# A change to a kernel

A Trainium2 kernel in raw Bass. Each change is traced through the code before it is run; then its result is given, and at the end why.

## The inputs

From the reference program:

~~~python
kernel_name = 'mk_flamingo_gated_d2_seqx_r4_5f97be'
~~~

The reference program's inputs, by name, type and shape:

~~~text
x: float32 [1, 2048, 256]
ctx_2048: float32 [1, 1601, 512]
mask_BxS2_if0: int32 [1, 1601]
g_xattn: float32 [2]
g_ffn: float32 [2]
L0_xattn_W_in: float32 [256, 256]
L0_xattn_b_in: float32 [256]
L0_xattn_g_res: float32 [256]
L0_xattn_g_init: float32 [512]
L0_ffn_base_w: float32 [256, 256]
L0_ffn_base_b: float32 [256]
L0_ffn_lora_A: float32 [256, 8]
L0_ffn_lora_B: float32 [8, 8, 256]
L0_ffn_router_w: float32 [8, 256]
L0_ffn_router_b: float32 [8]
L1_xattn_w_qkv: float32 [768, 256]
L1_xattn_w_proj: float32 [256, 256]
L1_xattn_b_proj: float32 [256]
L1_ffn_expert_weights: float32 [2048, 2]
L1_ffn_expert_indices: int32 [2048, 2]
L1_ffn_w1_A: float32 [512, 256]
L1_ffn_w1_B: float32 [512, 1024]
L1_ffn_w2_A: float32 [512, 1024]
L1_ffn_w2_B: float32 [512, 256]
~~~

## The kernel

This version passes the check below. Parts that the changes do not touch are left out, as marked.

~~~python
import math
from contextlib import ExitStack
import numpy as np
import concourse.bass as bass
from concourse import mybir
F32 = mybir.dt.float32
BF16 = mybir.dt.bfloat16
I32 = mybir.dt.int32
U32 = mybir.dt.uint32
ALU = mybir.AluOpType
ACT = mybir.ActivationFunctionType
AX = mybir.AxisListType.X
P = 128
T, C = 2048, 256
CC = C // P
NT = T // P
U = 4
NC = 1601
CT = -(-NC // P)
TAIL = NC - (CT - 1) * P
HEADS, D = 16, 16
G = 4
NG = HEADS // G
QB = 512
NQ = T // QB
KEYS = T + NC
KT = NT + CT
KPAD = KT * P
CH = 512
NCH = -(-KEYS // CH)
SLOTS = 6
K_RUNS = ((0, 3), (0, 2), (0, 1))
Q_RUNS = ((0, 3), (1, 2), (2, 1))
K_LOADS, Q_LOADS = len(K_RUNS), SLOTS
SR = SLOTS * D
E, RK, FF = 8, 64, 1024
NF = FF // P
NP = E // 2
R8 = 8
LN_EPS = 1e-5
PR = 3
C_ID, C_TRI, C_ONE, C_L0, C_L1, C_EC = 0, P, 2 * P, 3 * P, 4 * P, 5 * P
C_ALL = C_EC + NP
def width(c):
    return min(CH, KEYS - c * CH)
def rows(kt):
    return P if kt < KT - 1 else TAIL
def build(nc, a, out):
# ... lines 49 to 51 left out
    qd = nc.dram_tensor("q_parts", (3 * D, HEADS, T), BF16)
    kd = nc.dram_tensor("k_parts", (3 * D, HEADS, KPAD), BF16)
    depool = nc.dram_tensor("depool", (CT * P, C), F32)
    ctx = ExitStack()
    with ctx:
        def sb(name, shape, dtype=F32, stack=ctx):
            return stack.enter_context(nc.sbuf_tensor(name, shape, dtype))
        def sem(name):
            return ctx.enter_context(nc.semaphore(name))
        sc_ps = [ctx.enter_context(nc.psum_tensor(f"sc_ps{i}", [P, 2, 512], F32)) for i in range(2)]
        pv_ps = ctx.enter_context(nc.psum_tensor("pv_ps", [P, 512], F32))
        mx_ps = [ctx.enter_context(nc.psum_tensor(f"mx_ps{i}", [P, 512], F32)) for i in range(3)]
# ... lines 64 to 66 left out
        X = sb("X", [P, NT, C])
# ... lines 68 to 71 left out
        gates = sb("gates", [P, 4])
        gates_in = sb("gates_in", [P, 4])
        bn = sb("bn", [P, U, 6])
# ... lines 75 to 79 left out
        xs = [sb(f"xs{u}", [P, C]) for u in range(U)]
        hT = [sb(f"hT{u}", [P, CC, P]) for u in range(U)]
        tmp = [sb(f"tmp{u}", [P, C]) for u in range(U)]
        mvu = sb("mvu", [P, U, 2])
        xnew = [sb(f"xnew{u}", [P, C]) for u in range(U)]
        w_pr = sb("w_pr", [P, CC, C])
        b_pr = sb("b_pr", [P, C])
        attn = sb("attn", [P, NT, C])
        values = ExitStack()
        V = sb("V", [P, KT, C], F32, values)
# ... lines 90 to 92 left out
        tanh_done, sq_done = sem("tanh_done"), sem("sq_done")
        sqrt_in, sqrt_out = sem("sqrt_in"), sem("sqrt_out")
        cum_in, cum_mm, hot_ready, cnt_mm, cum2_in, cum2_mm, plug_ready = (sem(n) for n in (
            "cum_in", "cum_mm", "hot_ready", "cnt_mm", "cum2_in", "cum2_mm", "plug_ready"))
        u_ready, dep_mm, dep_ev, dep_out, gathered = (sem(n) for n in ("u_ready", "dep_mm", "dep_ev", "dep_out", "gathered"))
        ck_tr, ck_p0, ck_r1, ck_p1, ck_p2 = (sem(n) for n in ("ck_tr", "ck_p0", "ck_r1", "ck_p1", "ck_p2"))
        ck_out = sem("ck_out")
        ph = {}
        for n in "abce":
            for s in ("xs_ready", "xT_mm", "hT_ready", "out_mm"):
                ph[n, s] = sem(f"{n}_{s}")
        lg_ready, ex_ready, m64_ready, m64_tr, m64_ev, lora_mm = (sem(n) for n in (
            "lg_ready", "ex_ready", "m64_ready", "m64_tr", "m64_ev", "lora_mm"))
        c_p0, c_r1, c_p1, c_p2 = (sem(n) for n in ("c_p0", "c_r1", "c_p1", "c_p2"))
        qk_out = [sem(f"qk_out{b}") for b in range(NT // U)]
        km_in = [sem(f"km_in{c}") for c in range(NCH)]
        kx_in = [sem(f"kx_in{c}") for c in range(NCH)]
        q_in = [sem(f"q_in{i}") for i in range(NQ)]
        fill_done, vg_ready, qk_mm, exp_done, pv_mm, mx_mm, mx_red = (sem(n) for n in (
            "fill_done", "vg_ready", "qk_mm", "exp_done", "pv_mm", "mx_mm", "mx_red"))
        mst_ready, mrow_mm, mrow_ready, m_in, oT_ready, oT_tr, norm_done = (sem(n) for n in (
            "mst_ready", "mrow_mm", "mrow_ready", "m_in", "oT_ready", "oT_tr", "norm_done"))
        moe_w_in, tok_in, f_xs, f_tr, f_hT, s1_mm, u_ev, s2_mm, gelu_done, s3_mm, z_ready, y_mm, y_done, y_out = (
            sem(n) for n in ("moe_w_in", "tok_in", "f_xs", "f_tr", "f_hT", "s1_mm", "u_ev", "s2_mm",
# ... lines 117 to 147 left out
        gate = [sb(f"gate{u}", [P, R8], BF16, early) for u in range(U)]
# ... lines 149 to 151 left out
        PB = sb("PB", [P, 3, 4, T], BF16, later)
        CP = sb("CP", [P, 3, CC, CT * P], BF16, later)
        GB = sb("GB", [P, NT, C], F32, later)
# ... lines 155 to 157 left out
        CK = sb("CK", [P, CT, C], F32, early)
        UU = sb("UU", [P, CT, C], F32, early)
        sb("to_PB_end", [P, 3 * 4 * T // 2 - T - 2 * CT * C], F32, early)
        HOT = sb("HOT", [P, CT, T], BF16, early)
        early.close()
        att = ExitStack()
        KX = sb("KX", [P, G, KEYS], BF16, att)
        Vg = sb("Vg", [P, KT, G, 2 * D], F32, att)
        PX = [sb(f"PX{i}", [P, G, QB], F32, att) for i in range(PR)]
# ... lines 167 to 173 left out
        KM = sb("KM", [P, G, KEYS], BF16, att)
        QS = [sb(f"QS{i}", [P, G, QB], BF16, att) for i in range(NQ)]
# ... lines 176 to 185 left out
        XT = sb("XT", [P, CC, T], F32, moe)
        UT = sb("UT", [P, NP, QB], F32, moe)
        GE = [sb(f"GE{i}", [P, 2, QB], F32, moe) for i in range(2)]
        CB = sb("CB", [P, NP, QB], F32, moe)
        CB1 = sb("CB1", [P, QB], F32, moe)
        Z = sb("Z", [P, NP, QB], F32, moe)
# ... lines 192 to 194 left out
        def step_of(kt, i):
            if kt >= PR:
                return KT * i + kt - PR
            return KT * (i - 1) + max(k for k in range(KT) if k % PR == kt % PR)
        M_OPS = 4 * G * NCH
        FIRST = T // CH
        NARROW = NCH - 1
        M_ORDER = [(c, q) for c in [*range(FIRST, NARROW), *range(FIRST)] for q in range(4 * G)]
        for q in range(4 * G):
            M_ORDER.insert(8 + 7 * q, (NARROW, q))
        M_FREE = [M_ORDER.index((c, 4 * G - 1)) + 1 for c in range(NCH)]
        LEAD = 4
        def m_ops(kt):
            at = range(M_OPS * (kt + LEAD) // KT, M_OPS * (kt + 1 + LEAD) // KT)
            return [(1 + n // M_OPS, n % M_OPS) for n in at]
        NEGATE = KT - LEAD
        TURN = NEGATE + 1
# ... lines 212 to 218 left out
        def ring_bank(use):
            return mx_ps[ring_at[use] % 3]
        def taken(g, last_use):
            kind, qb, kt, k = last_use
            i = g * NQ + qb
            known = isinstance(g, int)
            if kind == "m":
                ahead, n = m_ops(kt)[k]
                if known and not 0 <= i + ahead < NG * NQ:
                    return None
                return mx_red, (i + ahead) * M_OPS + n + 1
            if kind == "out":
                return None if known and i < 1 else (norm_done, i)
            return None if known and not 0 <= i + 1 < NG * NQ else (mrow_ready, i + 2)
        def wait_ring(pe, g, use):
            at = ring_at[use] - 3
            while at > -len(ring):
                before = ring[at]
                got = before and taken(g if at >= 0 else g - 1, before)
                if got:
                    pe.wait_ge(*got)
                    return
                at -= 3
        XT_AT = [6, 12, 18, 24]
        DEP_PIECES = [slice(0, 5), slice(5, 9), slice(9, CT)]
        N_W = 11
        TOKB = [slice(4 * i, 4 * i + 4) for i in range(NQ)]
        BODIES = NT // U
        def all_parts_out(eng):
            for done in qk_out:
                eng.wait_ge(done, 16 * 6)
        LOOPED = BODIES - 2
        def tile(i, u, ahead):
            t = i * U + u + ahead
            if isinstance(i, int) and not 0 <= t < NT:
                return None
            return t, (u + ahead) % U
        def run_slots(eng, slot, enter=None, leave=None, mark=None):
            for u in range(-2, U):
                slot(-1, u)
            if mark:
                mark()
            with eng.Fori(0, LOOPED) as i:
                if enter:
                    enter(i)
                for u in range(U):
                    slot(i, u)
            if leave:
                leave()
            for i in range(LOOPED, BODIES):
                for u in range(U):
                    slot(i, u)
        @block.sync
        def _(sp):
# ... lines 273 to 289 left out
            def parts_out(i):
                sp.wait_ge(c_p2, i * U + U)
                tok = slice(i * QB, i * QB + QB)
                for s in range(3):
                    sp.dma_start(kd[D * s:D * s + D].rearrange("(c d) h t -> (d h) c t", c=CC)[:, :, tok], PB[:, s, CC:2 * CC, tok]).then_inc(qk_out[i], 16)
                    sp.dma_start(qd[D * s:D * s + D].rearrange("(c d) h t -> (d h) c t", c=CC)[:, :, tok], PB[:, s, 0:CC, tok]).then_inc(qk_out[i], 16)
            def load_q(g, qb):
                at = 0
                for part, n in Q_RUNS:
                    for _ in range(n):
                        src = qd[D * part:D * part + D, bass.ds(g * G, G), qb * QB:(qb + 1) * QB]
                        sp.dma_start(QS[qb][at:at + D, :, :], src).then_inc(q_in[qb], 16)
                        at += D
            def load_k(dst, done, g, c):
                cols = slice(c * CH, c * CH + width(c))
                at = 0
                for part, n in K_RUNS:
                    src = kd[D * part:D * (part + n), bass.ds(g * G, G), cols]
                    sp.dma_start(dst[at:at + n * D, :, cols], src).then_inc(done[c], 16)
                    at += n * D
            def load_m(j):
                sp.wait_ge(mrow_ready, j + 1)
                sp.dma_start(QS[(j if isinstance(j, int) else 0) % NQ][SR:SR + 3, :, :], mrow[:, :]).then_inc(m_in, 16)
# ... lines 313 to 329 left out
            def group(g, last):
                for qb in range(NQ):
                    i = g * NQ + qb
                    sp.wait_ge(qk_mm, i * 2 * KT + 1)
                    if not last or qb + 2 < NQ:
                        load_q(g + (qb + 2) // NQ, (qb + 2) % NQ)
                    if last and qb == NQ - 1:
                        continue
                    if qb == NQ - 2 and not last:
                        for c in sorted(range(NCH), key=lambda c: max(M_FREE[c], M_FREE[0])):
                            sp.wait_ge(mx_mm, (i + 1) * M_OPS + max(M_FREE[c], M_FREE[0]))
                            load_k(KM, km_in, g + 1, c)
                    if qb == NQ - 1:
                        for c in range(NCH - 2):
                            sp.wait_ge(qk_mm, i * 2 * KT + 2 * 4 * (c + 1))
                            load_k(KX, kx_in, g + 1, c)
                    sp.wait_ge(mrow_ready, i + 2)
                    sp.dma_start(QS[(qb + 1) % NQ][SR:SR + 3, :, :], mrow[:, :]).then_inc(m_in, 16)
                    if qb == NQ - 1:
                        for c in range(NCH - 2, NCH):
                            sp.wait_ge(qk_mm, i * 2 * KT + min(2 * 4 * (c + 1), 2 * KT))
                            load_k(KX, kx_in, g + 1, c)
# ... lines 352 to 354 left out
            group(NG - 1, True)
            sp.wait_ge(norm_done, NG * NQ)
            sp.dma_start(w1a[:, :, :], a["w1a"].rearrange("(c p) n -> p c n", p=P)).then_inc(moe_w_in, 16)
            for e in range(E):
# ... lines 359 to 389 left out
            def copy_v(g, c):
                n = min(4, KT - 4 * c)
                r = P if 4 * c + n < KT else TAIL
                src = V[0:r, 4 * c:4 * c + n, bass.ds(g * G * D, G * D)].rearrange("p k (h d) -> p k h d", h=G)
                pool.tensor_copy(Vg[0:r, 4 * c:4 * c + n, :, 0:D], src).then_inc(vg_ready, 1)
# ... lines 395 to 401 left out
        def _(act):
            act.dma_start(gates_in[:, 0:4], a["gates"].to_broadcast([P, 4])).then_inc(weights_in, 16)
            act.dma_start(w_in[:, :, :], a["w_in"].rearrange("(c p) n -> p c n", p=P)).then_inc(weights_in, 16)
            act.dma_start(w_b0[:, :, :], a["w_b0"].rearrange("(c p) n -> p c n", p=P)).then_inc(weights_in, 16)
            act.dma_start(w_lb[:, :], a["w_lb"]).then_inc(weights_in, 16)
            act.dma_start(b_in[:, :], a["b_in"].to_broadcast([P, C])).then_inc(weights_in, 16)
            act.dma_start(b_b0[:, :], a["b_b0"].to_broadcast([P, C])).then_inc(weights_in, 16)
            act.dma_start(b_pr[:, :], a["b_pr"].to_broadcast([P, C])).then_inc(weights_in, 16)
            act.dma_start(b_rt[:, :], a["b_rt"].to_broadcast([P, R8])).then_inc(weights_in, 16)
            act.dma_start(g_ini[:, :], a["g_ini"].to_broadcast([P, C])).then_inc(weights_in, 16)
            act.dma_start(g_res[:, :], a["g_res"]).then_inc(weights_in, 16)
            act.dma_start(bn[:, 0, :], a["consts"][:, 0:6]).then_inc(weights_in, 16)
            act.wait_ge(weights_in, 16 * N_W)
            act.activation(gates[:, :], gates_in[:, :], ACT.Tanh).then_inc(tanh_done, 1)
            act.wait_ge(ck_in, 32)
            for j in range(CT):
                act.activation(sq_junk[:, :], CK[:, j, :], ACT.Square, accum_out=ss[:, j:j + 1]).then_inc(sq_done, 1)
                act.wait_ge(sq_done, j + 1)
            def sqrt(dst, src, n):
                act.wait_ge(sqrt_in, n)
                act.activation(dst, src, ACT.Sqrt).then_inc(sqrt_out, 1)
            sqrt(crt[:, :], crs[:, :], 1)
            for k in range(2 * 4):
                blk, c = divmod(k, CC)
                n = min(4, CT - 4 * blk) * P
                cols = slice(blk * QB, blk * QB + n)
                act.wait_ge(ck_tr, k + 1)
                act.activation(CP[:, 0, c, cols], tr_bank[k % 4][:, 0:n], ACT.Copy).then_inc(ck_p0, 1)
                act.wait_ge(ck_r1, k + 1)
                act.activation(CP[:, 1, c, cols], rest[k % 4][:, 0:n], ACT.Copy).then_inc(ck_p1, 1)
            sqrt(lns[:, :], lnv[:, :], 2)
            sqrt(lns[:, :], lnv[:, :], 3)
            def slot_a(i, u):
                if at := tile(i, u, 4):
                    act.wait_ge(ph["a", "xT_mm"], at[0] + 1)
                    for c in range(CC):
                        ins = act.activation(hT[at[1]][:, c, :], tr_bank[at[1]][:, c * P:(c + 1) * P], ACT.Copy, scale=g_res[:, c:c + 1])
                    ins.then_inc(ph["a", "hT_ready"], 1)
            run_slots(act, slot_a)
            def copy_hT(n, at):
                if at:
                    t, u = at
                    act.wait_ge(ph[n, "xT_mm"], t + 1)
                    act.activation(hT[u][:, :, :].rearrange("p c t -> p (c t)"), tr_bank[u][:, 0:C], ACT.Copy).then_inc(ph[n, "hT_ready"], 1)
            sqrt(lns[:, :], lnv[:, :], 4)
            def slot_b(i, u):
                if at := tile(i, u, 3):
                    t, w = at
                    act.wait_ge(lg_ready, t + 1)
                    act.activation(ex[w][:, :], lg[w][:, :], ACT.Exp, accum_out=esum[w][:, :]).then_inc(ex_ready, 1)
                if at := tile(i, u, 2):
                    t, w = at
                    act.wait_ge(m64_tr, t + 1)
                    act.activation(m64T[w][:, :], tr_bank[w][0:RK, C:C + P], ACT.Copy, scale=2.0).then_inc(m64_ev, 1)
                copy_hT("b", tile(i, u, 5))
            run_slots(act, slot_b)
            sqrt(lns[:, :], lnv[:, :], 5)
            def slot_c(i, u):
                if at := tile(i, u, 1):
                    t, w = at
                    act.wait_ge(ph["c", "out_mm"], t + 1)
                    act.activation(PB[:, 0, :, bass.ds(t * P, P)], out_bank[w].rearrange("p (k t) -> p k t", k=4), ACT.Copy).then_inc(c_p0, 1)
                if at := tile(i, u, 0):
                    t, w = at
                    act.wait_ge(c_r1, t + 1)
                    act.activation(PB[:, 1, :, bass.ds(t * P, P)], rest[w][:, :].rearrange("p (k t) -> p k t", k=4), ACT.Copy).then_inc(c_p1, 1)
                copy_hT("c", tile(i, u, 3))
            run_slots(act, slot_c)
            all_parts_out(act)
            act.wait_ge(ck_out, 16 * 3)
            act.wait_ge(c_p2, NT)
            act.sem_inc(exp_done, EXP0)
            def keep_turned(j, qb):
                act.wait_ge(mrow_mm, j + 1)
                if not (isinstance(j, int) and j == 0):
                    act.wait_ge(m_in, 16 * j)
                act.activation(mrow[:, :], ring_bank(("turn", qb, TURN, 0))[0:3 * G, :], ACT.Copy).then_inc(mrow_ready, 1)
            def evacuate(i):
                act.wait_ge(pv_mm, PV0 + KT * (i + 1))
                if not (isinstance(i, int) and i == 0):
                    act.wait_ge(oT_tr, i)
                act.activation(oT[:, :], pv_ps[:, :], ACT.Copy).then_inc(oT_ready, 1)
            def group_exps(g):
                for qb in range(NQ):
                    i = g * NQ + qb
                    known = isinstance(g, int)
                    for kt in range(KT):
                        r = rows(kt)
                        if kt == TURN + 1 and not (known and i + 1 >= NG * NQ):
                            keep_turned(i + 1, qb)
                        for p in range(2):
                            if p == 0:
                                act.wait_ge(pv_mm, PV0 + step_of(kt, i) + 1)
                            act.wait_ge(qk_mm, i * 2 * KT + 2 * kt + p + 1)
                            act.activation(PX[kt % PR][0:r, 2 * p:2 * p + 2, :], sc_ps[p][0:r, :, :], ACT.Exp,
                                           scale=D ** -0.5).then_inc(exp_done, 1)
                        if kt == 0 and not (known and i == 0):
                            evacuate(i - 1)
            keep_turned(0, NQ - 1)
            group_exps(0)
            with act.Fori(1, NG - 1) as g:
                group_exps(g)
            group_exps(NG - 1)
            evacuate(NG * NQ - 1)
            run_slots(act, lambda i, u: copy_hT("e", tile(i, u, 4)))
            sqrt(lns[:, :], lnv[:, :], 6)
            def keep_xT(b, u):
                act.wait_ge(f_tr, b * 4 + u + 1)
                act.activation(XT[:, :, bass.ds(b * QB + u * P, P)], mx_ps[u % 2][:, 0:C].rearrange("p (c t) -> p c t", c=CC),
                               ACT.Copy).then_inc(f_hT, 1)
            def token_block(b, last):
                for p in range(NP):
                    act.wait_ge(s1_mm, b * NP + p + 1)
                    act.activation(UT[:, p, :], mx_ps[p % 2][:, :], ACT.Copy).then_inc(u_ev, 1)
                for n in range(NP * NF):
                    act.wait_ge(s2_mm, b * (NP * NF) + n + 1)
                    act.activation(GE[n % 2][:, :, :], sc_ps[n % 2][:, :, :], ACT.Gelu).then_inc(gelu_done, 1)
                    if n in XT_AT and not last:
                        keep_xT(b + 1, XT_AT.index(n))
            for u in range(4):
# ... lines 522 to 526 left out
        def _(v):
            cnt = [0]
            base = [0]
            def steps(ins):
                cnt[0] += 1
                ins.then_inc(dve, 1)
                return cnt[0]
            def after(n):
                v.wait_ge(dve, base[0] + n)
            def link(ins):
                after(steps(ins))
            def enter(i, per):
                base[0] = fixed[0] + i * per
                cnt[0] = 0
            def leave(n, per):
                assert cnt[0] == per, (cnt[0], per)
                fixed[0] += n * per
                base[0], cnt[0] = fixed[0], 0
            def mark():
                fixed[0] = base[0] + cnt[0]
# ... lines 547 to 558 left out
            for j in range(CT):
                v.tensor_scalar(HOT[:, j, :], iota[:, :], bidx[:, j:j + 1], None, ALU.is_equal).then_inc(hot_ready, 1)
            v.wait_ge(cnt_mm, 1)
            v.tensor_scalar(bnd[:, :], tr_bank[1][:, 0:NT], 1.0, None, ALU.min).then_inc(cum2_in, 1)
            v.wait_ge(cum2_mm, 1)
            link(v.tensor_tensor_scan(off2[:, :], ones[:, 0:NT], tr_bank[2][:, NT:2 * NT], 0.0, ALU.mult, ALU.add))
# ... lines 565 to 578 left out
            link(v.scalar_tensor_tensor(out=crs[:, :], in0=crt[:, :], scalar=float(C), in1=ss[:, :], op0=ALU.mult, op1=ALU.add))
            v.tensor_scalar(crs[:, :], crs[:, :], 1.0 / (2 * C), 1e-5, ALU.mult, ALU.add).then_inc(sqrt_in, 1)
            v.wait_ge(sqrt_out, 1)
            link(v.reciprocal(crs[:, :], crt[:, :]))
            link(v.tensor_scalar(crs[:, :], crs[:, :], u_scale, None, ALU.mult))
            v.wait_ge(weights_in, 16 * N_W)
            for j in range(CT):
                v.scalar_tensor_tensor(out=UU[:, j, :], in0=CK[:, j, :], scalar=crs[:, j:j + 1], in1=g_ini[:, :],
                                       op0=ALU.mult, op1=ALU.mult).then_inc(u_ready, 1)
            for j in range(CT):
                v.wait_ge(dep_mm, min(j + 2, CT))
                v.tensor_tensor(out=UU[:, j, :].rearrange("p (h d) -> p d h", h=HEADS),
                                in0=out_bank[j % 4][:, 0:C].rearrange("p (d h) -> p d h", h=HEADS),
                                in1=b_in[:, :].rearrange("p (h d) -> p d h", h=HEADS), op=ALU.add).then_inc(dep_ev, 1)
            for k in range(2 * 4):
                blk, c = divmod(k, CC)
# ... lines 595 to 600 left out
            def update(fresh, stats, n, bias, gate, beside, source, ahead):
                beside = iter(beside)
                def between():
                    for step in beside:
                        step()
                        return
                if stats:
                    ts, us = stats
                    n_stats = steps(v.bn_stats(bn[:, us, :], xnew[us][:, :]))
                between()
                if fresh:
                    tf, uf = fresh
                    v.wait_ge(lora_mm if n == "b" else ph[n, "out_mm"], tf + 1)
                    n_sum = steps(v.tensor_tensor(out=tmp[uf][:, :], in0=out_bank[uf][:, 0:C], in1=bias(tf), op=ALU.add))
                between()
                if stats:
                    after(n_stats)
                    steps(v.tensor_scalar(X[:, ts, :], xnew[us][:, :], 1.0, None, ALU.mult))
                    n_aggr = steps(v.bn_aggr(mvu[:, us, :], bn[:, us, :]))
                between()
                if fresh:
                    after(n_sum)
                    n_new = steps(v.scalar_tensor_tensor(out=xnew[uf][:, :], in0=tmp[uf][:, :], scalar=gates[:, gate:gate + 1],
                                                         in1=X[:, tf, :], op0=ALU.mult, op1=ALU.add))
                between()
                if stats:
                    after(n_aggr)
                    steps(v.tensor_scalar(mv[:, ts, :], mvu[:, us, :], 1.0, None, ALU.mult))
                for step in beside:
                    step()
                source(ahead)
                if fresh:
                    after(n_new)
            def layernorm_scale(n):
                v.tensor_scalar(lnv[:, :], mv[:, :, 1], 1.0, LN_EPS, ALU.mult, ALU.add).then_inc(sqrt_in, 1)
                v.wait_ge(sqrt_out, n)
                link(v.reciprocal(rstd[:, :], lns[:, :]))
            def normalise(at, scale, done):
                if not at:
                    return
                t, u = at
                v.tensor_scalar(xs[u][:, :], X[:, t, :], mv[:, t, 0:1], scale[:, bass.ds(t, 1)],
                                ALU.subtract, ALU.mult).then_inc(done, 1)
            v.wait_ge(x_in, 16)
            mark()
            for t in range(NT):
                steps(v.bn_stats(bn[:, t % U, :], X[:, t, :]))
                if t:
                    after(cnt[0] - 1)
                    steps(v.bn_aggr(mv[:, t - 1, :], bn[:, (t - 1) % U, :]))
            after(cnt[0])
            link(v.bn_aggr(mv[:, NT - 1, :], bn[:, (NT - 1) % U, :]))
            layernorm_scale(2)
            link(v.tensor_tensor(out=rstd2[:, :], in0=rstd[:, :], in1=rstd[:, :], op=ALU.mult))
            link(v.tensor_tensor(out=rstd2[:, :], in0=rstd2[:, :], in1=mv[:, :, 1], op=ALU.mult))
            v.tensor_scalar(lnv[:, :], rstd2[:, :], 1.0, 1e-5, ALU.mult, ALU.add).then_inc(sqrt_in, 1)
            v.wait_ge(sqrt_out, 3)
            link(v.reciprocal(rstd2[:, :], lns[:, :]))
            link(v.tensor_tensor(out=rstd[:, :], in0=rstd[:, :], in1=rstd2[:, :], op=ALU.mult))
            v.wait_ge(tanh_done, 1)
            def slots(slot, per):
                run_slots(v, slot, lambda i: enter(i, per * U), lambda: leave(LOOPED, per * U), mark)
                after(cnt[0])
                mark()
            def linear_slots(n, source, bias, gate, ready=lambda: None):
                def slot(i, u):
                    fresh, stats = tile(i, u, 1), tile(i, u, 0)
                    if fresh and not stats:
                        ready()
                    update(fresh, stats, n, bias, gate, [], source, tile(i, u, 5))
                slots(slot, 6)
            linear_slots("a", lambda at: normalise(at, rstd, ph["a", "xs_ready"]), lambda t: GB[:, t, :], 0,
                         lambda: v.wait_ge(gathered, 16 * NT))
            layernorm_scale(4)
            def slot_b(i, u):
                beside = []
                at3, at2 = tile(i, u, 3), tile(i, u, 2)
                number = {}
                if at3:
                    t3, w3 = at3
                    def logits():
                        v.wait_ge(ph["b", "out_mm"], t3 + 1)
                        number["lg"] = steps(v.tensor_tensor(out=lg[w3][:, :], in0=out_bank[w3][:, C:C + R8], in1=b_rt[:, :], op=ALU.add))
                    def logits_max():
                        after(number["lg"])
                        number["max"] = steps(v.reduce_max(lmx[w3][:, :], lg[w3][:, :], AX))
                    def logits_less_max():
                        after(number["max"])
                        v.tensor_scalar(lg[w3][:, :], lg[w3][:, :], lmx[w3][:, :], None, ALU.subtract).then_inc(lg_ready, 1)
                if at2:
                    t2, w2 = at2
                    def one_over_sum():
                        v.wait_ge(ex_ready, t2 + 1)
                        number["rcp"] = steps(v.reciprocal(esum[w2][:, :], esum[w2][:, :]))
                    def gate_weights():
                        after(number["rcp"])
                        number["gate"] = steps(v.tensor_scalar(gate[w2][:, :], ex[w2][:, :], esum[w2][:, :], None, ALU.mult))
                    def gated_rows():
                        after(number["gate"])
                        v.tensor_tensor(out=m64[w2][:, 0:R8, :],
                                        in0=out_bank[w2][:, C + R8:C + 2 * R8].unsqueeze(1).to_broadcast([P, R8, R8]),
                                        in1=gate[w2][:, :].unsqueeze(2).to_broadcast([P, R8, R8]), op=ALU.mult).then_inc(m64_ready, 1)
                if at2:
                    one_over_sum()
                if at3:
                    logits()
                if at2:
                    gate_weights()
                    beside.append(gated_rows)
                if at3:
                    beside += [logits_max, logits_less_max]
                update(tile(i, u, 1), tile(i, u, 0), "b", lambda t: b_b0[:, :], 1, beside,
                       lambda at: normalise(at, rstd, ph["b", "xs_ready"]), tile(i, u, 6))
            slots(slot_b, 10)
            layernorm_scale(5)
            def slot_c(i, u):
                if at := tile(i, u, 0):
                    t, w = at
                    v.wait_ge(c_p0, t + 1)
                    v.tensor_tensor(out=rest[w][:, :].rearrange("p (k t) -> p k t", k=4),
                                    in0=out_bank[w].rearrange("p (k t) -> p k t", k=4), in1=PB[:, 0, :, bass.ds(t * P, P)],
                                    op=ALU.subtract).then_inc(c_r1, 1)
                    link(v.tensor_copy(V[:, t, :], tr_bank[w][:, C:2 * C]))
                    v.wait_ge(c_p1, t + 1)
                    v.tensor_tensor(out=PB[:, 2, :, bass.ds(t * P, P)], in0=rest[w][:, :].rearrange("p (k t) -> p k t", k=4),
                                    in1=PB[:, 1, :, bass.ds(t * P, P)], op=ALU.subtract).then_inc(c_p2, 1)
                normalise(tile(i, u, 4), rstd, ph["c", "xs_ready"])
            slots(slot_c, 1)
            v.wait_ge(ck_out, 16 * 3)
            def maxima(g, qb, kt, part=slice(0, None)):
                for k, (ahead, n) in list(enumerate(m_ops(kt)))[part]:
                    if isinstance(g, int) and not 0 <= g * NQ + qb + ahead < NG * NQ:
                        continue
                    c, q = M_ORDER[n]
                    v.wait_ge(mx_mm, (g * NQ + qb + ahead) * M_OPS + n + 1)
                    v.reduce_max(mp[:, q, c:c + 1], ring_bank(("m", qb, kt, k))[:, 0:width(c)], AX).then_inc(mx_red, 1)
            def negated_maxima(j):
                at = [0]
                def first():
                    v.wait_ge(mx_red, (j + 1) * M_OPS)
                    link(v.reduce_max(mm[:, :, :].rearrange("p t h -> p (t h)"), mp[:, :, :], AX))
                def part_0():
                    at[0] = steps(v.tensor_scalar(mst[:, :, 0, :], mm[:, :, :], -1.0, None, ALU.mult))
                def what_is_left():
                    after(at[0])
                    at[0] = steps(v.scalar_tensor_tensor(out=mr[:, :, :], in0=mm[:, :, :], scalar=-1.0, in1=mst[:, :, 0, :],
                                                         op0=ALU.mult, op1=ALU.subtract))
                def part_1():
                    after(at[0])
                    at[0] = steps(v.tensor_copy(mst[:, :, 1, :], mr[:, :, :]))
                def part_2():
                    after(at[0])
                    v.tensor_tensor(out=mst[:, :, 2, :], in0=mr[:, :, :], in1=mst[:, :, 1, :], op=ALU.subtract).then_inc(mst_ready, 1)
                return [first, part_0, what_is_left, part_1, part_2]
            def normalise_out(g, qb, bank):
                i = g * NQ + qb
                v.wait_ge(oT_tr, i + 1)
                ps = bank[:, :].rearrange("p (t h d) -> p t h d", t=4, h=G)
                link(v.reciprocal(rcp[:, :, :], ps[:, :, :, D]))
                v.tensor_tensor(out=attn[:, TOKB[qb], bass.ds(g * G * D, G * D)].rearrange("p t (h d) -> p t h d", h=G),
                                in0=ps[:, :, :, 0:D], in1=rcp[:, :, :].unsqueeze(3).to_broadcast([P, 4, G, D]),
                                op=ALU.mult).then_inc(norm_done, 1)
            def group(g, blocks=range(NQ), kts=range(KT), exps=True):
                for qb in blocks:
                    i = g * NQ + qb
                    known = isinstance(g, int)
                    follows = not (known and i + 1 >= NG * NQ)
                    behind = exps and not (known and i == 0)
                    for kt in kts:
                        if kt == 3 and behind:
                            normalise_out(g - (qb == 0), (qb - 1) % NQ, ring_bank(("out", qb, 2, 0)))
                        chain = negated_maxima(i + 1) if kt == NEGATE and follows else []
                        for k in range(len(m_ops(kt))):
                            if chain:
                                chain.pop(0)()
                            maxima(g, qb, kt, slice(k, k + 1))
                        for step in chain:
                            step()
# ... lines 779 to 782 left out
            mark()
            per = 5 * NQ
            with v.Fori(1, NG - 1) as g:
                enter(g - 1, per)
                group(g)
            leave(NG - 2, per)
            group(NG - 1)
            normalise_out(NG - 1, NQ - 1, mx_ps[0])
            v.wait_ge(norm_done, NG * NQ)
            def take_attn(at):
                if at:
                    v.tensor_copy(xs[at[1]][:, :], attn[:, at[0], :]).then_inc(ph["e", "xs_ready"], 1)
            linear_slots("e", take_attn, lambda t: b_pr[:, :], 2)
            layernorm_scale(6)
            for u in range(4):
                normalise((u, u), rstd, f_xs)
            v.sem_inc(y_done, Y0)
            v.wait_ge(tok_in, 64)
            mark()
            def token_block(b, last):
                tok = bass.ds(b * QB, QB)
                for p in range(NP):
                    v.scalar_tensor_tensor(out=CB[:, p, :], in0=idx[:, 0, tok], scalar=ecol[:, p:p + 1], in1=wts[:, 0, tok],
                                           op0=ALU.is_equal, op1=ALU.mult)
                    link(v.scalar_tensor_tensor(out=CB1[:, :], in0=idx[:, 1, tok], scalar=ecol[:, p:p + 1], in1=wts[:, 1, tok],
                                                op0=ALU.is_equal, op1=ALU.mult))
# ... lines 809 to 813 left out
                for p in range(NP):
                    v.wait_ge(s3_mm, b * (NP * NF) + (p + 1) * NF)
                    v.tensor_tensor(out=Z[:, p, :], in0=(pv_ps, tr_ps)[p % 2][:, :], in1=CB[:, p, :], op=ALU.mult).then_inc(z_ready, 1)
                for u in range(4):
                    t = b * 4 + u
                    v.wait_ge(y_mm, t + 1)
                    v.scalar_tensor_tensor(out=X[:, t, :], in0=out_bank[u][:, 0:C], scalar=gates[:, 3:4],
                                           in1=X[:, t, :], op0=ALU.mult, op1=ALU.add).then_inc(y_done, 1)
            with v.Fori(0, NQ - 1) as b:
                enter(b, 2 * NP)
# ... lines 824 to 827 left out
        def _(pe):
            def mm2(o, l, r, start=True, stop=True):
                return pe.matmul(o, l, r, start=start, stop=stop)
# ... lines 831 to 862 left out
            def turn(n, at):
                if at:
                    t, u = at
                    pe.wait_ge(ph[n, "xs_ready"], t + 1)
                    for c in range(CC):
                        ins = pe.transpose(tr_bank[u][:, c * P:(c + 1) * P], xs[u][:, c * P:(c + 1) * P], ident)
                    ins.then_inc(ph[n, "xT_mm"], 1)
            def project(n, at, w, stop=True):
                t, u = at
                pe.wait_ge(ph[n, "hT_ready"], t + 1)
                for c in range(CC):
                    ins = mm2(out_bank[u][:, 0:C], hT[u][:, c, :], w[:, c, 0:C], c == 0, stop and c == CC - 1)
                return ins
            def linear_slot(n, w):
                def slot(i, u):
                    turn(n, tile(i, u, 4))
                    if at := tile(i, u, 3):
                        project(n, at, w).then_inc(ph[n, "out_mm"], 1)
                return slot
            pe.wait_ge(weights_in, 16 * N_W)
            run_slots(pe, linear_slot("a", w_in))
            def base_and_router(at):
                if at:
                    t, u = at
                    pe.wait_ge(ph["b", "hT_ready"], t + 1)
                    for c in range(CC):
                        mm2(out_bank[u][:, C:C + 2 * R8], hT[u][:, c, :], w_b0[:, c, C:C + 2 * R8], c == 0, c == CC - 1)
                    project("b", at, w_b0, stop=False).then_inc(ph["b", "out_mm"], 1)
            def slot_b(i, u):
                at = tile(i, u, 2)
                if at:
                    t, w = at
                    pe.wait_ge(m64_ready, t + 1)
                    pe.transpose(tr_bank[w][:, C:C + P], m64[w][:, :, :].rearrange("p e r -> p (e r)"), ident).then_inc(m64_tr, 1)
                turn("b", tile(i, u, 5))
                base_and_router(tile(i, u, 4))
                if at:
                    pe.wait_ge(m64_ev, t + 1)
                    mm2(out_bank[w][:, 0:C], m64T[w][:, :], w_lb[:, :], False, True).then_inc(lora_mm, 1)
            run_slots(pe, slot_b)
            def slot_c(i, u):
                turn("c", tile(i, u, 3))
                if at := tile(i, u, 2):
                    t, w = at
                    pe.wait_ge(ph["c", "hT_ready"], t + 1)
                    for c in range(CC):
                        mm2(tr_bank[w][:, C:2 * C], hT[w][:, c, :], w_qkv[:, c, 2 * C:3 * C], c == 0, c == CC - 1)
                    for k in range(4):
                        for c in range(CC):
                            ins = mm2(out_bank[w][:, k * P:(k + 1) * P], w_qkv[:, c, k * P:(k + 1) * P], hT[w][:, c, :],
                                      c == 0, c == CC - 1)
                    ins.then_inc(ph["c", "out_mm"], 1)
            pe.wait_ge(late_w_in, 32)
            run_slots(pe, slot_c)
# ... lines 917 to 932 left out
            def turn_maxima(g, qb):
                pe.wait_ge(mst_ready, g * NQ + qb + 2)
                use = ("turn", qb, TURN, 0)
                wait_ring(pe, g, use)
                for t in range(4):
                    ins = pe.matmul(ring_bank(use)[0:3 * G, t * P:(t + 1) * P], mst[:, t, :, :].rearrange("p r h -> p (r h)"), ident_b[:, :],
                                    start=True, stop=True)
                ins.then_inc(mrow_mm, 1)
            def scores(g, qb, kt, p):
                i = g * NQ + qb
                r = rows(kt)
                if qb == 0 and p == 0 and kt % 4 == 0:
                    pe.wait_ge(kx_in[kt // 4], 16 * K_LOADS * (g + 1))
                pe.wait_ge(exp_done, i * 2 * KT + 2 * kt + p - 1 + EXP0)
                for h in (2 * p, 2 * p + 1):
                    ins = pe.matmul(sc_ps[p][0:r, h % 2, :], KX[0:SR + 3, h, kt * P:kt * P + r], QS[qb][0:SR + 3, h, :],
                                    start=True, stop=True)
                ins.then_inc(qk_mm, 1)
            def weigh(g, qb, kt):
                i = g * NQ + qb
                r = rows(kt)
                if qb == 0 and kt % 4 == 0:
                    pe.wait_ge(vg_ready, g * NCH + kt // 4 + 1)
                pe.wait_ge(exp_done, i * 2 * KT + 2 * kt + 2 + EXP0)
                for h in range(G):
                    ins = pe.matmul(pv_ps[32 * h:32 * h + 32, :], Vg[0:r, kt, h, :], PX[kt % PR][0:r, h, :],
                                    start=kt == 0, stop=kt == KT - 1)
                ins.then_inc(pv_mm, 1)
            def turn_out(i, bank):
                pe.wait_ge(oT_ready, i + 1)
                for t in range(4):
                    ins = pe.transpose(bank[:, t * P:(t + 1) * P], oT[:, t * P:(t + 1) * P], ident)
                ins.then_inc(oT_tr, 1)
# ... lines 966 to 972 left out
            def group(g):
                for qb in range(NQ):
                    i = g * NQ + qb
                    known = isinstance(g, int)
                    follows = not (known and i + 1 >= NG * NQ)
                    behind = not (known and i == 0)
                    pe.wait_ge(m_in, 16 * (i + 1))
                    for kt in range(KT):
                        scores(g, qb, kt, 0)
                        maxima(g, qb, kt, slice(0, 1))
                        scores(g, qb, kt, 1)
                        maxima(g, qb, kt, slice(1, 3))
                        if kt:
                            if kt == 1 and behind:
                                pe.wait_ge(oT_ready, i)
                            weigh(g, qb, kt - 1)
                        elif behind:
                            weigh(g - (qb == 0), (qb - 1) % NQ, KT - 1)
                        maxima(g, qb, kt, slice(3, None))
                        if kt == 2 and behind:
                            wait_ring(pe, g, ("out", qb, 2, 0))
                            turn_out(i - 1, ring_bank(("out", qb, 2, 0)))
                        if kt == TURN and follows:
                            turn_maxima(g, qb)
# ... lines 997 to 1000 left out
            weigh(NG - 1, NQ - 1, KT - 1)
            pe.wait_ge(mx_red, NG * NQ * M_OPS)
            pe.wait_ge(mrow_ready, NG * NQ)
            pe.wait_ge(norm_done, NG * NQ - 1)
            turn_out(NG * NQ - 1, mx_ps[0])
            pe.wait_ge(norm_done, NG * NQ)
            run_slots(pe, linear_slot("e", w_pr))
            def turn_tokens(b, u):
                t = b * 4 + u
                pe.wait_ge(f_xs, t + 1)
                if u >= 2:
                    pe.wait_ge(f_hT, t - 1)
                for c in range(CC):
                    ins = pe.transpose(mx_ps[u % 2][:, c * P:(c + 1) * P], xs[u][:, c * P:(c + 1) * P], ident)
                ins.then_inc(f_tr, 1)
# ... lines 1016 to 1023 left out
                def up(p, f):
                    n = p * NF + f
                    if f == 0:
                        pe.wait_ge(u_ev, b * NP + p + 1)
                    if n == 0:
                        pe.wait_ge(y_done, b * 4 + Y0)
                    if n >= 2:
                        pe.wait_ge(gelu_done, b * (NP * NF) + n - 1)
                    for e in range(2):
                        ins = mm2(sc_ps[f % 2][:, e, :], w1b[:, 2 * p + e, f * P:(f + 1) * P], UT[:, p, :])
                    ins.then_inc(s2_mm, 1)
                def down(p, f):
                    n = p * NF + f
                    if f == 0 and p >= 2:
                        pe.wait_ge(z_ready, b * NP + p - 1)
                    pe.wait_ge(gelu_done, b * (NP * NF) + n + 1)
                    for e in range(2):
                        ins = mm2((pv_ps, tr_ps)[p % 2][RK * e:RK * e + RK, :], w2a[:, f, 2 * p + e, :], GE[f % 2][:, e, :], f == 0, f == NF - 1)
                    ins.then_inc(s3_mm, 1)
# ... lines 1043 to 1073 left out
def kernel(**inputs):
# ... lines 1075 to 1084 left out
    def by_dim(w):
        return w.reshape(-1, HEADS, D).transpose(0, 2, 1).reshape(-1, C)
# ... lines 1087 to 1101 left out
    for name, arr in arrays.items():
        arr = np.ascontiguousarray(arr)
        feeds["in_" + name] = arr
        aps[name] = nc.dram_tensor("in_" + name, arr.shape, _mybir.dt.from_np(arr.dtype), kind="ExternalInput").ap()
    out = nc.dram_tensor("out_0", (T, C), _mybir.dt.float32, kind="ExternalOutput").ap()
# ... lines 1107 to 1110 left out
~~~

## The check

Each version is built for the chip and then run in the instruction-level simulator with its race detector on. The run must end, and the outputs must be finite and agree with the reference within bounds. A version can fail by a data race, a semaphore race, a deadlock, NaN or inf, wrong values, a read of memory that it has not written, or a refusal by the build. The simulator fills memory that was never written with NaN and refuses most reads of bytes that still belong to an earlier tile.

## Change 1, to the kernel above

~~~diff
--- before.py
+++ after.py
@@ -99,7 +99,7 @@
         ck_out = sem("ck_out")
         ph = {}
         for n in "abce":
-            for s in ("xs_ready", "xT_mm", "hT_ready", "out_mm"):
+            for s in ("xs_ready", "xT_mm", "hT_ready", "out_mm", "x_new", "x_kept"):
                 ph[n, s] = sem(f"{n}_{s}")
         lg_ready, ex_ready, m64_ready, m64_tr, m64_ev, lora_mm = (sem(n) for n in (
             "lg_ready", "ex_ready", "m64_ready", "m64_tr", "m64_ev", "lora_mm"))
@@ -431,12 +431,19 @@
                 act.activation(CP[:, 1, c, cols], rest[k % 4][:, 0:n], ACT.Copy).then_inc(ck_p1, 1)
             sqrt(lns[:, :], lnv[:, :], 2)
             sqrt(lns[:, :], lnv[:, :], 3)
+            def keep_x(n, at):
+                if at:
+                    t, u = at
+                    act.wait_ge(ph[n, "x_new"], t + 1)
+                    act.activation(X[:, t, :], xnew[u][:, :], ACT.Copy).then_inc(ph[n, "x_kept"], 1)
             def slot_a(i, u):
                 if at := tile(i, u, 4):
                     act.wait_ge(ph["a", "xT_mm"], at[0] + 1)
                     for c in range(CC):
                         ins = act.activation(hT[at[1]][:, c, :], tr_bank[at[1]][:, c * P:(c + 1) * P], ACT.Copy, scale=g_res[:, c:c + 1])
                     ins.then_inc(ph["a", "hT_ready"], 1)
+                keep_x("a", tile(i, u, 0))
+            act.sem_inc(ph["a", "x_kept"], U)
             run_slots(act, slot_a)
             def copy_hT(n, at):
                 if at:
@@ -454,6 +461,8 @@
                     act.wait_ge(m64_tr, t + 1)
                     act.activation(m64T[w][:, :], tr_bank[w][0:RK, C:C + P], ACT.Copy, scale=2.0).then_inc(m64_ev, 1)
                 copy_hT("b", tile(i, u, 5))
+                keep_x("b", tile(i, u, 0))
+            act.sem_inc(ph["b", "x_kept"], U)
             run_slots(act, slot_b)
             sqrt(lns[:, :], lnv[:, :], 5)
             def slot_c(i, u):
@@ -503,7 +512,15 @@
                 group_exps(g)
             group_exps(NG - 1)
             evacuate(NG * NQ - 1)
-            run_slots(act, lambda i, u: copy_hT("e", tile(i, u, 4)))
+            act.sem_inc(ph["e", "x_kept"], U)
+            act.wait_ge(norm_done, NG * NQ)
+            def slot_e(i, u):
+                copy_hT("e", tile(i, u, 4))
+                keep_x("e", tile(i, u, 0))
+                if at := tile(i, u, 5):
+                    t, w = at
+                    act.activation(xs[w][:, :], attn[:, t, :], ACT.Copy).then_inc(ph["e", "xs_ready"], 1)
+            run_slots(act, slot_e)
             sqrt(lns[:, :], lnv[:, :], 6)
             def keep_xT(b, u):
                 act.wait_ge(f_tr, b * 4 + u + 1)
@@ -613,15 +630,15 @@
                     v.wait_ge(lora_mm if n == "b" else ph[n, "out_mm"], tf + 1)
                     n_sum = steps(v.tensor_tensor(out=tmp[uf][:, :], in0=out_bank[uf][:, 0:C], in1=bias(tf), op=ALU.add))
                 between()
-                if stats:
-                    after(n_stats)
-                    steps(v.tensor_scalar(X[:, ts, :], xnew[us][:, :], 1.0, None, ALU.mult))
-                    n_aggr = steps(v.bn_aggr(mvu[:, us, :], bn[:, us, :]))
-                between()
                 if fresh:
                     after(n_sum)
-                    n_new = steps(v.scalar_tensor_tensor(out=xnew[uf][:, :], in0=tmp[uf][:, :], scalar=gates[:, gate:gate + 1],
-                                                         in1=X[:, tf, :], op0=ALU.mult, op1=ALU.add))
+                    v.wait_ge(ph[n, "x_kept"], tf + 1)
+                    v.scalar_tensor_tensor(out=xnew[uf][:, :], in0=tmp[uf][:, :], scalar=gates[:, gate:gate + 1],
+                                           in1=X[:, tf, :], op0=ALU.mult, op1=ALU.add).then_inc(ph[n, "x_new"], 1)
+                if stats:
+                    if not fresh:
+                        after(n_stats)
+                    n_aggr = steps(v.bn_aggr(mvu[:, us, :], bn[:, us, :]))
                 between()
                 if stats:
                     after(n_aggr)
@@ -630,7 +647,7 @@
                     step()
                 source(ahead)
                 if fresh:
-                    after(n_new)
+                    v.wait_ge(ph[n, "x_new"], tf + 1)
             def layernorm_scale(n):
                 v.tensor_scalar(lnv[:, :], mv[:, :, 1], 1.0, LN_EPS, ALU.mult, ALU.add).then_inc(sqrt_in, 1)
                 v.wait_ge(sqrt_out, n)
@@ -658,17 +675,19 @@
             link(v.reciprocal(rstd2[:, :], lns[:, :]))
             link(v.tensor_tensor(out=rstd[:, :], in0=rstd[:, :], in1=rstd2[:, :], op=ALU.mult))
             v.wait_ge(tanh_done, 1)
-            def slots(slot, per):
+            def slots(slot, per, n=None):
                 run_slots(v, slot, lambda i: enter(i, per * U), lambda: leave(LOOPED, per * U), mark)
                 after(cnt[0])
                 mark()
+                if n:
+                    v.wait_ge(ph[n, "x_kept"], NT + U)
             def linear_slots(n, source, bias, gate, ready=lambda: None):
                 def slot(i, u):
                     fresh, stats = tile(i, u, 1), tile(i, u, 0)
                     if fresh and not stats:
                         ready()
                     update(fresh, stats, n, bias, gate, [], source, tile(i, u, 5))
-                slots(slot, 6)
+                slots(slot, 4, n)
             linear_slots("a", lambda at: normalise(at, rstd, ph["a", "xs_ready"]), lambda t: GB[:, t, :], 0,
                          lambda: v.wait_ge(gathered, 16 * NT))
             layernorm_scale(4)
@@ -711,7 +730,7 @@
                     beside += [logits_max, logits_less_max]
                 update(tile(i, u, 1), tile(i, u, 0), "b", lambda t: b_b0[:, :], 1, beside,
                        lambda at: normalise(at, rstd, ph["b", "xs_ready"]), tile(i, u, 6))
-            slots(slot_b, 10)
+            slots(slot_b, 8, "b")
             layernorm_scale(5)
             def slot_c(i, u):
                 if at := tile(i, u, 0):
@@ -789,10 +808,7 @@
             group(NG - 1)
             normalise_out(NG - 1, NQ - 1, mx_ps[0])
             v.wait_ge(norm_done, NG * NQ)
-            def take_attn(at):
-                if at:
-                    v.tensor_copy(xs[at[1]][:, :], attn[:, at[0], :]).then_inc(ph["e", "xs_ready"], 1)
-            linear_slots("e", take_attn, lambda t: b_pr[:, :], 2)
+            linear_slots("e", lambda at: None, lambda t: b_pr[:, :], 2)
             layernorm_scale(6)
             for u in range(4):
                 normalise((u, u), rstd, f_xs)
@@ -877,6 +893,8 @@
                 def slot(i, u):
                     turn(n, tile(i, u, 4))
                     if at := tile(i, u, 3):
+                        if not tile(i, u, 4):
+                            pe.wait_ge(ph[n, "x_new"], at[0] + 1 - U)
                         project(n, at, w).then_inc(ph[n, "out_mm"], 1)
                 return slot
             pe.wait_ge(weights_in, 16 * N_W)
~~~

### Trace

1. Hunks in order.
- `ph` gains `x_new` and `x_kept` for a, b, c and e, which is 8 semaphores.
- ACT gains `keep_x`, which writes `X[:, t, :]` from `xnew[u]`. It is used in slots a, b and e, with `sem_inc(x_kept, U)` before each phase.
- ACT `slot_e` also writes `xs[w]` from `attn`, after a wait on `norm_done`.
- DVE `update` drops its X copy. The `xnew` write now signals `x_new` and waits on `x_kept`.
- `slots` takes `n` and waits for `x_kept >= NT + U`. The step counts go 6→4 and 10→8. `take_attn` is removed.
- PE `linear_slot` gains a wait on `x_new` when no tile is left to turn.

2. Build matters. The printed names come to about 100 semaphores, so 8 more stay under the 256 on the core, of which some are reserved. Operands: ACT reads fp32 SBUF and writes fp32 SBUF, which is legal, and `X[:, t, :]` with a loop-valued t is the form DVE used before. No buffer grows. The Trainium skill's page on ScalarE activation LUTs says copy sits in every table set as filler, so a Copy beside Exp needs no other set.

3. Step counts. A full linear slot now counts bn_stats, n_sum, bn_aggr and the mv copy, which is 4. Slot b adds lg, max, rcp and gate, making 8. `leave` asserts 4·4 = 16 and 8·4 = 32, and both agree. `fixed` is set by `mark` after warm-up and `enter` uses the same `per`.

4. Index s = 4i+u, running from -6 to 15. DVE slot s: stats tile s, fresh tile s+1, source s+5. ACT slot a: hT s+4, keep s. PE: turn s+4, project s+3.

5. Is `xnew[uf]` overwritten while ACT still reads it? For tf = 0..3 the wait is `x_kept >= 1..4`, met by `sem_inc` of 4. For tf = 4 it needs 5, so tile 0 has been kept. For tf = 15 it needs 16, so tile 11 has been kept. The slot is exactly tf-4. Across phases, `v.wait_ge(ph[n, "x_kept"], NT + U)` needs 20 = 4+16, so every copy has landed before phase b begins.

6. Can two increments confuse `x_kept`? Both come from ACT, and the sequencer issues the 4 before any keep of that phase. A value of 5 can only mean one keep is done. Each phase has its own semaphore.

7. DVE read after write. The Trainium skill's VectorE page warns that the DRAIN does not protect a same-engine read after write, so each pair needs a wait.
- `bn_stats` on `xnew[us]` in slot s reads tile s, written in slot s-1, whose end has `v.wait_ge(ph[n, "x_new"], tf + 1)`.
- `tmp` is covered by `after(n_sum)`.
- `bn_aggr` needs `bn_stats`. With fresh, `after(n_sum)` is a later count on the same in-order queue and so covers n_stats. Without fresh (s = 15) there is `after(n_stats)`.
- The mv copy has `after(n_aggr)`.

8. Who reads X against ACT's writes? The fresh instruction reads X[tf] and is itself the increment ACT waits for. Normalise of tile t ran at slot t-5 (t-6 in b), earlier on DVE's queue. Phases b and c normalise X only after the 20-count wait. The MoE reads and rewrites X after phase e's own 20-count wait.

9. `beside` in b. It holds gated_rows, logits_max and logits_less_max. Three `between()` calls remain and a final loop takes leftovers. Each step carries its own `after(number[...])`, with the number set earlier, so none is lost.

10. Phase a/b cycles. ACT keep(s) needs DVE slot s-1, which needs `out_mm` s+1 from PE slot s-3 and thus hT from ACT slot s-4. DVE fresh s+1 needs keep(s-3), from ACT slot s-3. For b: ACT slot s waits for `lg_ready` s+4 from DVE slot s. That slot needs ex from ACT slot s-1, lora from PE slot s-1, m64_ev from ACT slot s-1 and keep(s-3). Every edge points backward or to an earlier entry of the same slot, so no cycle closes.

11. Phase e start. ACT waits for `norm_done >= NG * NQ`, so all of attn is written. The last `norm_done` needs `turn_out`, which needs `evacuate(NG*NQ-1)`, issued before the wait. Slot -5: xs tile 0. PE slot -4 turns it, and ACT slot -4 copies hT 0 and then writes xs 1. Middle s = 4: ACT copies hT 8, keeps tile 4, writes xs 9. Keep 4 needs DVE slot 3, `out_mm` 5, PE slot 1, which needs xs tile 5 from ACT slot 0. It progresses.

12. Is `xs[w]` overwritten while PE transposes? ACT slot s writes tile s+5 over tile s+1, and it first waited for `xT_mm >= s+5`. For the last, s = 10, that is 15 and the old tile is 11. At s = -1, tile 4 over tile 0, the wait is 4. The first four writes follow phase c, whose transposes ACT waited for in `copy_hT`.

13. Does PE overwrite `out_bank` while DVE reads it in e? This used to rest on DVE's `xs_ready`. Project s+3 replaces tile s-1. The turn in that slot waits for `xs_ready >= s+5`, from ACT slot s-1, after keep(s-1) had waited for `x_new >= s`. The sum of tile s-1 is therefore finished. At s = 12 there is no turn: the last `xs_ready` came from ACT slot 10, after keep(10), yet tile 15 replaces tile 11. The added wait is `x_new >= 15+1-4 = 12`, so tile 11 is complete and the hole closes. In the loop `tile` is always a tuple, so the branch is only emitted at s = 12.

14. `tr_bank` in e: the turn of tile s+4 replaces tile s, read by ACT at slot s-4, before the `xs_ready` from slot s-1. Phase b's last base, tile 15 at s = 11, replaces tile 11. PE has waited for `m64_ready >= 14` from DVE slot 11, after the sum of tile 11 in slot 10.

15. After e, DVE normalises into `xs[u]` with `f_xs`. DVE has seen `out_mm` reach 16, which follows every transpose. The definitions of `out_bank` and `tr_bank` are left out; the ordering above is by tile index and was traced on the printed names.

16. Weighing: no printed line leaves an access unordered, a count off or a cycle. The riskiest new access is PE's project of tile 15 into `out_bank[3]` in phase e, closed by `pe.wait_ge(ph[n, "x_new"], at[0] + 1 - U)`. ACT's Copy keeps fp32 values, so the numbers should match. The forecast is that the version passes.

Verdict before the run: it passes the check (chance of passing: 91 in 100).

### Result

The version passed the check.

## Why change 1 passed

A near version failed with a data race:

~~~text
PsumBankConflict: PSUM bank conflict (core 0): PE WRITE(sc_ps0) and the earlier DVE READ(sc_ps0) both use PSUM bank 0, partitions 0-31, and nothing orders them: the earlier instruction is DVE instruction #2655 and engine PE is only synchronized with DVE instructions through #2654.
Prior Instruction I-9894 : DVE TensorTensor wait:S[e_out_mm]>=1 out=[dt.float32@tmp0_set:[[256, 128], [1, 256]]] in=[dt.float32@sc_ps0_set:[[1024, 128], [1, 256]], dt.float32@b_pr_set:[[256, 128], [1, 256]]] op=AluOpType.add  update:S[dve]++1
[cut]
~~~

From that version to this one:

~~~diff
--- before.py
+++ after.py
@@ -517,8 +517,8 @@
             def slot_e(i, u):
                 copy_hT("e", tile(i, u, 4))
+                keep_x("e", tile(i, u, 0))
                 if at := tile(i, u, 5):
                     t, w = at
                     act.activation(xs[w][:, :], attn[:, t, :], ACT.Copy).then_inc(ph["e", "xs_ready"], 1)
-                keep_x("e", tile(i, u, 0))
             run_slots(act, slot_e)
             sqrt(lns[:, :], lnv[:, :], 6)
@@ -894,4 +894,6 @@
                     turn(n, tile(i, u, 4))
                     if at := tile(i, u, 3):
+                        if not tile(i, u, 4):
+                            pe.wait_ge(ph[n, "x_new"], at[0] + 1 - U)
                         project(n, at, w).then_inc(ph[n, "out_mm"], 1)
                 return slot
~~~

The easiest place to break is the reuse of `out_bank` in phase e. PE's `project` of tile s+3 overwrites the bank of tile s-1, which DVE's `tensor_tensor` into `tmp` must have read. DVE used to write `xs` itself, so `xs_ready` carried that order. ACT now writes `xs`.

In this version `keep_x("e", tile(i, u, 0))` stands before the `xs` write. For tile 4, PE waits for `xs_ready` 6. ACT gives it in slot 0 after keep 0 has waited for `x_new` 1, which follows the sum of tile 0.

The near version had the keep after the write, so count 6 needed nothing of tile 0's sum. The message shows that gap: the DVE read waits on `e_out_mm` 1 and writes `tmp0`, so it is tile 0's sum. PE is synchronised only through #2654, one short of #2655. The PE write is likely tile 4's `project`, since the message does not name the tile.

At the tail nothing is turned in slot 12. Tile 15 replaces tile 11, while keep 10 proves only `x_new` 11. The added PE wait asks for 15+1-4 = 12. A run with that wait alone missing was not run.

The deciding rule, from the Trainium skill's PSUM page and the message: accesses by two engines to one bank and quadrant must be ordered.

The trace in hindsight. The forecast was right. Step 13 decided it: it asked what replaced DVE's `xs_ready` as proof that the sum was finished, found keep(s-1) before the `xs` write, and found the tail closed by `x_new >= 12`. The near version's message confirms the first half. Step 13 used tile indices because the definition of `out_bank` is left out; the message places the phase e read for tile 0 in `sc_ps0`, bank 0. The pass also settles the doubts about step counts, slot cycles and `beside` for the simulator. It settles nothing about the chip.

To carry over. When a producer moves to another engine, list what its semaphore also proved about the old engine's earlier reads, then check that the new engine has waited for those reads before it increments. Check the last slots separately, where that handshake is no longer issued but the bank is still reused.
